# A change to a kernel

A Trainium2 kernel in Tile for eight cores. Each change is traced through the code before it is run; then its result is given, and at the end why.

## The inputs

From the reference program:

~~~python
kernel_name = 'mk_adj_ffn_d1_adj_r2_484092'
~~~

The reference program's inputs, by name, type and shape, before any split over the cores:

~~~text
x: bfloat16 [2048, 256]
adj: bfloat16 [2048, 2048]
L0_gnn_W1: bfloat16 [256, 256]
L0_gnn_b1: bfloat16 [256]
L0_gnn_W3: bfloat16 [256, 256]
L0_gnn_b3: bfloat16 [256]
L0_gnn_Wf: bfloat16 [256, 256]
L0_gnn_bf: bfloat16 [256]
L0_ffn_gate_w: bfloat16 [256, 8]
L0_ffn_W1: bfloat16 [8, 256, 1024]
L0_ffn_W2: bfloat16 [8, 1024, 256]
L0_ffn_W3: bfloat16 [8, 256, 1024]
~~~

## The kernel

This version passes the check below.

~~~python
from contextlib import ExitStack
from concourse import mybir
import concourse.bass as bass
from concourse import dve_ops
from concourse.libnrt import PhysicalAddress, get_dma_mask_from_physical, logical_to_physical_core_id
from concourse.masks import make_identity
BF = mybir.dt.bfloat16
I32 = mybir.dt.int32
FP = mybir.dt.float16
F32 = mybir.dt.float32
U32 = mybir.dt.uint32
AF = mybir.ActivationFunctionType
OP = mybir.AluOpType
ET = mybir.EngineType
GROUPS = [list(range(8))]
def input_shard_spec():
    return {"adj": (("core_a", "core_b", "hbm"), None), "x": (("core_a", "core_b", "hbm"), None),
            "L0_ffn_W1": (None, None, "hbm"), "L0_ffn_W3": (None, None, "hbm"), "L0_ffn_W2": (None, "hbm", None)}
def after(tc, late, early, why):
    tc.add_manual_dep(late.ins, early.ins.name, mybir.DependencyInfo(mybir.DependencyClass.Sync, mybir.DependencyReason.DATA), reason=why)
def core(arm, rank):
    return logical_to_physical_core_id(arm.logical - arm.logical % 8 + rank, arm.node_id_4, trn_type="TRN2")
def lanes(src, dst):
    return get_dma_mask_from_physical(src, dst)
def kernel(tc, ins, outs):
    nc = tc.nc
    pid = nc.sync.partition_id()
    with tc.sbuf_pool(name="const", bufs=1) as cp, tc.sbuf_pool(name="work", bufs=1) as wp:
        adjs = [cp.tile([128, 2, 512], BF, name=f"adj{c}") for c in range(4)]
        av = ins["adj"].rearrange("(a p) (c j) -> c p a j", p=128, c=4)
        w1 = cp.tile([128, 2, 256], BF, name="w1")
        w3 = cp.tile([128, 2, 256], BF, name="w3")
        wf = cp.tile([128, 2, 256], BF, name="wf")
        xo = cp.tile([128, 2, 256], BF, name="xo")
        bias = cp.tile([128, 3, 2], BF, name="bias")
        bfr = cp.tile([1, 256], BF, name="bfr")
        gw = cp.tile([128, 2, 8], BF, name="gw")
        W1 = [cp.tile([128, 2, 512], BF, name=f"fw1_{e}") for e in range(8)]
        W3 = [cp.tile([128, 2, 512], BF, name=f"fw3_{e}") for e in range(8)]
        W2 = [cp.tile([128, 4, 256], BF, name=f"fw2_{e}") for e in range(8)]
        def load_weights(lo, hi, behind):
            for w in range(lo, hi):
                e = w // 3
                t, nm = ((W1[e], "L0_ffn_W1"), (W3[e], "L0_ffn_W3"), (W2[e], "L0_ffn_W2"))[w % 3]
                after(tc, nc.sync.dma_start(out=t[:], in_=ins[nm][e].rearrange("(k p) h -> p k h", p=128)), behind, "weights behind the exchange")
        ident = cp.tile([128, 128], BF, name="ident")
        eps = cp.tile([128, 1], F32, name="eps")
        nhalf = cp.tile([128, 1], F32, name="nhalf")
        onesr = cp.tile([1, 128], BF, name="onesr")
        avg = cp.tile([128, 128], BF, name="avg")
        dum = cp.tile([128, 512], BF, name="dum")
        scr = cp.tile([1, 8], F32, name="scr")
        kc = cp.tile([1, 4], I32, name="kc")
        scrp = cp.tile([1, 8], F32, name="scrp")
        biasf = cp.tile([128, 3, 2], F32, name="biasf")
        gwc = cp.tile([128, 2, 8], F32, name="gwc")
        adjT = [cp.tile([128, 4, 256], BF, name=f"adjT{c}") for c in range(4)]
        gwb = cp.tile([128, 2, 2, 8], BF, name="gwb")
        x1 = cp.tile([128, 2, 256], F32, name="x1")
        xn2 = cp.tile([128, 2, 256], FP, name="xn2")
        io4 = cp.tile([128, 2, 2, 8], F32, name="io4")
        ioS = cp.tile([128, 512], FP, name="ioS")
        oh = [cp.tile([128, 512], BF, name=f"oh{i}") for i in range(2)]
        pw = [cp.tile([128, 768], FP, name=f"pw{i}") for i in range(2)]
        pwl = [cp.tile([128, 256], FP, name=f"pwl{i}") for i in range(2)]
        pwt = [cp.tile([128, 512], FP, name=f"pwt{i}") for i in range(2)]
        idf = cp.tile([128, 128], FP, name="idf")
        xs = [cp.tile([128, 2, 768], BF, name=f"xs{s}") for s in range(2)]
        ct = [cp.tile([128, 16], I32, name=f"ct{s}") for s in range(2)]
        xr = [[cp.tile([128, 2, 256], BF, name=f"xr{s}_{e}") for e in range(8)] for s in range(2)]
        ys = [cp.tile([128, 2, 768], BF, name=f"ys{s}") for s in range(2)]
        yq = cp.tile([128, 2, 512], BF, name="yq")
        yT = cp.tile([128, 4, 256], BF, name="yT")
        pwT = cp.tile([128, 4, 256], FP, name="pwT")
        ohs = [cp.tile([128, 512], BF, name=f"ohs{i}") for i in range(2)]
        pw7 = cp.tile([128, 2, 256], FP, name="pw7")
        y7 = cp.tile([128, 2, 256], BF, name="y7")
        h15 = cp.tile([128, 4, 256], BF, name="h15")
        yo = [cp.tile([128, 2, 256], BF, name=f"yo{e}") for e in range(7)]
        tri = cp.tile([128, 128], BF, name="tri")
        ones = cp.tile([128, 128], BF, name="ones")
        oa = [cp.tile([128, 8, 256], BF, name=f"oa{i}") for i in range(2)]
        ob = [cp.tile([128, 256], BF, name=f"ob{i}") for i in range(2)]
        ua = [cp.tile([128, 8, 256], FP, name=f"ua{s}") for s in range(2)]
        ga = [cp.tile([128, 8, 256], FP, name=f"ga{s}") for s in range(2)]
        u = [wp.tile([128, 256], FP, name=f"u{s}") for s in range(2)]
        g = [wp.tile([128, 256], FP, name=f"g{s}") for s in range(2)]
        def swap(stack, dst, src, stream):
            cc = stack.enter_context(tc.collective(replica_groups=GROUPS, shared_outs=dst, sems=1, stream=stream))
            def send():
                for arm in tc.SwitchCoreId([ET.Pool], n=512):
                    to = core(arm, (arm.logical % 8) ^ 1)
                    pa = PhysicalAddress.from_phys(to)
                    mask = lanes(arm.pa.phys, to)
                    for d, s in zip(dst, src):
                        cc.remote_dma(d, s, remote_sem=cc.sems[0], pid=pa.pnc, routing_id=pa.rid, dma_engine_mask=mask)
                    cc.wait_inc(cc.sems[0], len(dst) * bin(lanes(to, arm.pa.phys)).count("1"), acquire=list(dst))
            return send
        order = {ET.PE, ET.Activation, ET.DVE, ET.SP, ET.Pool}
        yr = [cp.tile([128, 2, 256], BF, name=f"yr{b}") for b in range(4)]
        with tc.psum_pool(name="ps", bufs=2) as ps, tc.manual_schedule(engines=order):
            nc.sync.dma_start(out=xo[:], in_=ins["x"].rearrange("(k p) d -> p k d", p=128))
            nc.sync.dma_start(out=w1[:], in_=ins["L0_gnn_W1"].rearrange("(k p) h -> p k h", p=128))
            for c in range(4):
                nc.sync.dma_start(out=adjs[c][:], in_=av[c])
            nc.vector.memset(scr[:], 0.0)
            nc.vector.memset(dum[:], 0.0)
            nc.scalar.activation(scr[:], scr[:], AF.Sqrt)
            nc.vector.memset(eps[:], 1e-5)
            nc.vector.memset(nhalf[:], -0.5)
            nc.vector.memset(onesr[:], 1.0)
            nc.vector.memset(ones[:], 1.0)
            nc.vector.memset(avg[:], 1.0 / 256)
            make_identity(nc, ident[:])
            it = dict(allow_small_or_imprecise_dtypes=True)
            nc.gpsimd.iota(io4[:], [[0, 2], [0, 2], [1, 8]], base=0, channel_multiplier=0, **it)
            nc.gpsimd.iota(ioS[:], [[1, 512]], base=0, channel_multiplier=0, **it)
            for j, v in enumerate((1, 2, 256, 264)):
                nc.gpsimd.memset(kc[:, j:j + 1], v)
            nc.gpsimd.affine_select(out=tri[:], in_=ones[:], pattern=[[1, 128]], compare_op=OP.is_gt, fill=0.0, base=0, channel_multiplier=-1)
            def load_small(behind):
                small = [nc.sync.dma_start(out=w3[:], in_=ins["L0_gnn_W3"].rearrange("(k p) h -> p k h", p=128))]
                for i, nm in enumerate(("L0_gnn_b1", "L0_gnn_b3", "L0_gnn_bf")):
                    small.append(nc.sync.dma_start(out=bias[:, i, :], in_=ins[nm].rearrange("(k p) -> p k", p=128)))
                small.append(nc.sync.dma_start(out=gw[:], in_=ins["L0_ffn_gate_w"].rearrange("(k p) e -> p k e", p=128)))
                small.append(nc.sync.dma_start(out=bfr[:], in_=ins["L0_gnn_bf"].rearrange("(o n) -> o n", o=1)))
                small.append(nc.sync.dma_start(out=wf[:], in_=ins["L0_gnn_Wf"].rearrange("(k p) h -> p k h", p=128)))
                for d in small:
                    after(tc, d, behind, "small weights behind u")
            def warm(n, w=512):
                for _ in range(n):
                    wm = ps.tile([128, 512], F32, name="wm", tag="B", bufs=3)
                    nc.tensor.matmul(wm[:, 0:w], dum[:, 0:128], dum[:, 0:w], start=True, stop=True)
            def warmf(n):
                for _ in range(n):
                    wm = ps.tile([128, 512], F32, name="wf", tag="A", bufs=3)
                    nc.tensor.matmul(wm[:], dum[:, 0:128], dum[:], start=True, stop=True)
            def adj_tr(c):
                tp = ps.tile([128, 4, 256], BF, name="tp", tag="B" if c == 3 else "A", bufs=3)
                for k in range(4):
                    for a in range(2):
                        nc.tensor.transpose(tp[:, k, a * 128:(a + 1) * 128], adjs[c][:, a, k * 128:(k + 1) * 128], ident[:])
                (nc.vector.tensor_copy if c % 2 else nc.scalar.copy)(adjT[c][:], tp[:])
            def spread(dst, src, stream):
                with tc.collective(replica_groups=GROUPS, shared_outs=[dst[0][:], dst[1][:]], sems=2) as cc:
                    for i in range(2):
                        cc.remote_dma_broadcast_einops(dst[i][:], src[i][:], remote_sem=cc.sems[i], repeat="R p f -> S p R f")
                    for i in range(2):
                        cc.wait_inc(cc.sems[i], 16, acquire=[dst[i][:]])
                        nc.gpsimd.memset(scrp[:], 0.0)
            def adj_mm(src, done):
                a = [[ps.tile([128, 128], F32, name=f"a{m}{i}", tag="A" if i else "C", bufs=3 if i else 2) for i in range(2)] for m in range(2)]
                first = None
                for s in range(2):
                    for i in range(2):
                        for m in range(2):
                            for r in range(8):
                                kt = 2 * r + s
                                mm = nc.tensor.matmul(a[m][i][:], src[s][:, r, m * 128:(m + 1) * 128], adjT[kt // 4][:, kt % 4, i * 128:(i + 1) * 128], start=(s == 0 and r == 0), stop=(s == 1 and r == 7))
                                first = first or mm
                            if s:
                                done(m, i, a[m][i])
                return first
            def relu(h, b):
                def done(m, i, a):
                    if m:
                        nc.scalar.activation(h[:, m, i * 128:(i + 1) * 128], a[:], AF.Relu, bias=biasf[:, b, m:m + 1])
                    else:
                        nc.vector.tensor_scalar(out=h[:, m, i * 128:(i + 1) * 128], in0=a[:], scalar1=biasf[:, b, m:m + 1], scalar2=0.0, op0=OP.add, op1=OP.max)
                return done
            warm(4)
            st = wp.tile([128, 2, 6], F32, name="st")
            mv = wp.tile([128, 2, 2], F32, name="mv")
            sd = wp.tile([128, 2], F32, name="sd")
            nb = wp.tile([128, 2], F32, name="nb")
            rs = wp.tile([128, 2], F32, name="rs")
            xT = wp.tile([128, 2, 2, 128], BF, name="xT")
            for i in range(2):
                tpc = ps.tile([128, 2, 128], BF, name="tpc", tag="A", bufs=3)
                for k in range(2):
                    nc.tensor.transpose(tpc[:, k, :], xo[:, i, k * 128:(k + 1) * 128], ident[:])
                nc.scalar.copy(xT[:, i, :, :], tpc[:])
                nc.vector.bn_stats(st[:, i, :], xo[:, i, :])
                nc.vector.bn_aggr(mv[:, i, :], st[:, i, :])
                nc.scalar.activation(sd[:, i:i + 1], mv[:, i, 1:2], AF.Sqrt, bias=eps[:])
            csb = ps.tile([128, 256], F32, name="csb", tag="B", bufs=3)
            for k in range(2):
                nc.tensor.matmul(csb[:], ones[:], w1[:, k, :], start=(k == 0), stop=(k == 1))
            for i in range(2):
                nc.vector.reciprocal(rs[:, i:i + 1], sd[:, i:i + 1])
                nc.vector.scalar_tensor_tensor(out=nb[:, i:i + 1], in0=mv[:, i, 0:1], scalar=-1.0, in1=rs[:, i:i + 1], op0=OP.mult, op1=OP.mult)
            ur = wp.tile([128, 2, 256], F32, name="ur")
            for i in range(2):
                up = ps.tile([128, 256], F32, name="up", tag="B", bufs=3)
                for k in range(2):
                    nc.tensor.matmul(up[:], xT[:, i, k, :], w1[:, k, :], start=(k == 0), stop=(k == 1))
                nc.scalar.activation(ur[:, i, :], up[:], AF.Copy, scale=rs[:, i:i + 1])
                ul = nc.vector.scalar_tensor_tensor(out=u[i][:], in0=csb[:], scalar=nb[:, i:i + 1], in1=ur[:, i, :], op0=OP.mult, op1=OP.add)
            load_small(ul)
            spread(ua, u, "u")
            for b in range(2):
                nc.gpsimd.memset(oa[b][:], 0.0)
                nc.gpsimd.memset(xs[b][:, :, 512:768], 0.0)
            for b in range(4):
                nc.gpsimd.memset(yr[b][:], 0.0)
            for c in range(4):
                adj_tr(c)
            nc.vector.tensor_copy(biasf[:], bias[:])
            h1T = wp.tile([128, 2, 256], FP, name="h1T")
            relu1 = relu(h1T, 0)
            def gpart(i):
                gp = ps.tile([128, 256], F32, name="gp", tag="B", bufs=3)
                for k in range(2):
                    nc.tensor.matmul(gp[:], h1T[:, k, i * 128:(i + 1) * 128], w3[:, k, :], start=(k == 0), stop=(k == 1))
                nc.scalar.copy(g[i][:], gp[:])
            def done1(m, i, a):
                relu1(m, i, a)
                if i and not m:
                    gpart(0)
            f1 = adj_mm(ua, done1)
            load_weights(0, 2, f1)
            gm = ps.tile([128, 8], F32, name="gm", tag="B", bufs=3)
            for k in range(2):
                nc.tensor.matmul(gm[:], avg[:], gw[:, k, :], start=(k == 0), stop=(k == 1))
            warmf(1)
            gpart(1)
            for k in range(2):
                nc.vector.tensor_sub(gwc[:, k, :], gw[:, k, :], gm[:])
            spread(ga, g, "g")
            zp = [ps.tile([128, 256], F32, name=f"zp{i}", tag="B", bufs=3) for i in range(2)]
            for i in range(2):
                nc.tensor.matmul(zp[i][:], onesr[:], bfr[:], start=True, stop=False)
            warmf(4)
            nc.vector.tensor_copy(gwb[:, :, 0, :], gwc[:])
            nc.vector.tensor_sub(gwb[:, :, 1, :], gwc[:], gwb[:, :, 0, :])
            nc.scalar.activation(scr[:], scr[:], AF.Silu)
            lp = ps.tile([128, 2, 8], F32, name="lp", tag="B", bufs=3)
            for i in range(2):
                for k in range(2):
                    for j in range(2):
                        nc.tensor.matmul(lp[:, i, :], xT[:, i, k, :], gwb[:, k, j, :], start=(i == 0 and k == 0 and j == 0), stop=False)
            nc.gpsimd.memset(h15[:], 0.0)
            nc.vector.memset(ys[0][:], 0.0)
            nc.vector.tensor_copy(idf[:], ident[:])
            for i in range(2):
                nc.vector.memset(pw[i][:, 512:768], 0.0)
            for e in range(7):
                nc.vector.memset(yo[e][:], 0.0)
            ENG = {"pe": nc.tensor, "act": nc.scalar, "dve": nc.vector}
            num = {n: [[eng.alloc_register(f"n_{n}_{s}_{e}") for e in range(8)] for s in range(2)] for n, eng in ENG.items()}
            why = "prefix sums of counts that add up to 512"
            off = {}
            shp = [[nc.tensor.shape_register(8 * s + e) for e in range(8)] for s in range(2)]
            sha, shv = ([[(eng.shape_register(16 * s + 2 * e), eng.shape_register(16 * s + 2 * e + 1)) for e in range(8)] for s in range(2)] for eng in (nc.scalar, nc.vector))
            kr = {}
            for n, eng in ENG.items():
                kr[n] = [eng.alloc_register(f"k_{n}_{j}") for j in range(4)]
                eng.load(kr[n], kc[0:1, :])
            h2T = wp.tile([128, 2, 256], FP, name="h2T")
            f2 = adj_mm(ga, relu(h2T, 1))
            load_weights(2, 14, f2)
            ttT = wp.tile([128, 2, 256], FP, name="ttT")
            tt = wp.tile([128, 2, 256], F32, name="tt")
            zt = [ps.tile([128, 2, 128], F32, name=f"zt{i}", tag="C", bufs=2) for i in range(2)]
            for i in range(2):
                for m in range(2):
                    for k in range(2):
                        nc.tensor.matmul(zt[i][:, m, :], wf[:, k, m * 128:(m + 1) * 128], h2T[:, k, i * 128:(i + 1) * 128], start=(k == 0), stop=(k == 1))
                for m in range(2):
                    nc.scalar.activation(ttT[:, m, i * 128:(i + 1) * 128], zt[i][:, m, :], AF.Tanh, bias=biasf[:, 2, m:m + 1])
                for k in range(2):
                    nc.tensor.matmul(zp[i][:], h2T[:, k, i * 128:(i + 1) * 128], wf[:, k, :], start=False, stop=(k == 1))
                nc.scalar.activation(tt[:, i, :], zp[i][:], AF.Tanh)
            for i in range(2):
                for k in range(2):
                    for j in range(2):
                        nc.tensor.matmul(lp[:, i, :], ttT[:, k, i * 128:(i + 1) * 128], gwb[:, k, j, :], start=False, stop=(i == 1 and k == 1 and j == 1))
            warmf(4)
            mx = wp.tile([128, 2, 8], F32, name="mx")
            ix = wp.tile([128, 2, 8], U32, name="ix")
            sq2 = wp.tile([128, 2], F32, name="sq2")
            nm2 = wp.tile([128, 2], F32, name="nm2")
            x1c = wp.tile([128, 2, 256], F32, name="x1c")
            ve2 = wp.tile([128, 2], F32, name="ve2")
            rsd = wp.tile([128, 2], F32, name="rsd")
            junk = wp.tile([128, 256], F32, name="junk")
            nc.vector.tensor_add(x1[:, 0, :], tt[:, 0, :], xo[:, 0, :])
            nc.gpsimd.tensor_add(x1[:, 1, :], tt[:, 1, :], xo[:, 1, :])
            for i in range(2):
                nc.vector.max(mx[:, i, :], lp[:, i, :])
            for i in range(2):
                nc.vector.max_index(ix[:, i, :], mx[:, i, :], lp[:, i, :])
            cmp = wp.tile([128, 2, 2, 16], BF, name="cmp")
            ixb = ix[:, :, 0:2].unsqueeze(3).broadcast_to([128, 2, 2, 8])
            nc.vector.tensor_tensor(out=cmp[:, :, :, 0:8], in0=io4[:], in1=ixb, op=OP.is_equal)
            nc.vector.tensor_tensor(out=cmp[:, :, :, 8:16], in0=io4[:], in1=ixb, op=OP.is_gt)
            sel = wp.tile([128, 2, 16], BF, name="sel")
            nc.vector.tensor_add(sel[:], cmp[:, :, 0, :], cmp[:, :, 1, :])
            for i in range(2):
                nc.scalar.activation(junk[:], x1[:, i, :], AF.Identity, scale=-1.0 / 256, accum_out=nm2[:, i:i + 1])
                nc.scalar.activation(junk[:], x1[:, i, :], AF.Square, bias=nm2[:, i:i + 1], accum_out=sq2[:, i:i + 1])
                nc.scalar.activation(x1c[:, i, :], x1[:, i, :], AF.Identity, bias=nm2[:, i:i + 1])
            for i in range(2):
                nc.gpsimd.tensor_scalar(out=ve2[:, i:i + 1], in0=sq2[:, i:i + 1], scalar1=1.0 / 256, scalar2=1e-5, op0=OP.mult, op1=OP.add)
                nc.gpsimd.tensor_tensor(out=rsd[:, i:i + 1], in0=ve2[:, i:i + 1], in1=nhalf[:], op=OP.pow)
                nc.scalar.activation(xn2[:, i, :], x1c[:, i, :], AF.Copy, scale=rsd[:, i:i + 1])
            ltb = sel[:, :, 8:16]
            rkp = ps.tile([128, 2, 8], F32, name="rkp", tag="B", bufs=3)
            for i in range(2):
                if i:
                    nc.tensor.matmul(rkp[:, 1, :], ones[:], sel[:, 0, 0:8], start=True, stop=False)
                nc.tensor.matmul(rkp[:, i, :], tri[:], sel[:, i, 0:8], start=(i == 0), stop=False)
                nc.tensor.matmul(rkp[:, i, :], ones[:], ltb[:, 0, :], start=False, stop=False)
                nc.tensor.matmul(rkp[:, i, :], ones[:], ltb[:, 1, :], start=False, stop=True)
            cbp = ps.tile([128, 16], F32, name="cbp", tag="B", bufs=3)
            for i in range(2):
                nc.tensor.matmul(cbp[:], ones[:], sel[:, i, :], start=(i == 0), stop=(i == 1))
            warmf(3)
            t4 = wp.tile([128, 2, 2, 8], F32, name="t4")
            nc.vector.tensor_tensor(out=t4[:], in0=cmp[:, :, :, 0:8], in1=rkp[:].unsqueeze(2).broadcast_to([128, 2, 2, 8]), op=OP.mult)
            slot = wp.tile([128, 2, 2], F32, name="slot")
            nc.vector.reduce_sum(out=slot[:], in_=t4[:], axis=mybir.AxisListType.X)
            df = wp.tile([128, 2], F32, name="df")
            nc.vector.tensor_sub(df[:], mx[:, :, 0], mx[:, :, 1])
            for i in range(2):
                nc.vector.tensor_scalar(out=oh[i][:], in0=ioS[:], scalar1=slot[:, i, 0:1], scalar2=None, op0=OP.is_equal)
            for i in range(2):
                nc.vector.scalar_tensor_tensor(out=ohs[i][:], in0=ioS[:], scalar=slot[:, i, 1:2], in1=oh[i][:], op0=OP.is_equal, op1=OP.add)
                if i == 0:
                    nc.vector.tensor_mul(df[:], df[:], rsd[:])
            nc.vector.tensor_scalar(out=ct[0][:, 0:8], in0=cbp[:, 0:8], scalar1=1.0, scalar2=None, op0=OP.max)
            nc.vector.tensor_copy(ct[0][:, 8:16], cbp[:, 8:16])
            th = wp.tile([128, 2], F32, name="th")
            w1s = wp.tile([128, 2], F32, name="w1s")
            nc.scalar.activation(th[:], df[:], AF.Tanh, scale=0.5)
            def counts(s, names=("pe", "act", "dve")):
                for n in names:
                    eng = ENG[n]
                    r = num[n][s]
                    one, two, wa, wb = kr[n]
                    eng.load(r, ct[s][0:1, 0:8])
                    if n == "pe":
                        for q in range(2):
                            eng.move_shape(shp[s][4 * q:4 * q + 4], [[(one, v), (one, one), (one, one), (one, one)] for v in r[4 * q:4 * q + 4]])
                    else:
                        sh = sha if n == "act" else shv
                        for q in range(4):
                            eng.move_shape([*sh[s][2 * q], *sh[s][2 * q + 1]], [[(one, v), (w, two), (one, one), (one, one)] for v in r[2 * q:2 * q + 2] for w in (wa, wb)])
                    if n == "dve":
                        off["dve", s] = offsets(s, ET.DVE)
            def offsets(s, et):
                return nc.values_load_multi_w_load_instructions(ct[s][0:1, 8:16], engines=[et], min_val=0, max_val=512, skip_runtime_bounds_check_because=why)[1]
            nc.vector.tensor_scalar(out=w1s[:], in0=th[:], scalar1=-0.5, scalar2=0.5, op0=OP.mult, op1=OP.add)
            xp = [ps.tile([128, 512], F32, name=f"xp{k}", tag="C", bufs=2) for k in range(2)]
            for i in range(2):
                for k in range(2):
                    nc.tensor.matmul(xp[k][:], xn2[:, i, k * 128:(k + 1) * 128], ohs[i][:], start=(i == 0), stop=(i == 1))
            counts(0, ("pe",))
            for q in range(2):
                nc.scalar.copy(xs[0][:, 0, q * 256:(q + 1) * 256], xp[0][:, q * 256:(q + 1) * 256])
                lastx = nc.vector.tensor_copy(xs[0][:, 1, q * 256:(q + 1) * 256], xp[1][:, q * 256:(q + 1) * 256])
            load_weights(14, 24, lastx)
            for i in range(2):
                nc.scalar.activation(pwt[i][:], ohs[i][:], AF.Copy, scale=w1s[:, i:i + 1])
            counts(0, ("act", "dve"))
            def dyn(t, s):
                return t.shape_from_register(s)
            def region(b):
                s, e = blocks[b]
                if e:
                    n, eng = ("dve", nc.vector) if b < 3 else ("pool", nc.gpsimd)
                    eng.tensor_copy(xr[s][e][:], xs[s][:, :, bass.ds(off[n, s][e], 256)])
            hT = {}
            def pq(b, js=(0, 1)):
                s, e = blocks[b]
                rhs = xr[s][e][:] if e else xs[s][:, :, 0:256]
                if b not in hT:
                    hT[b] = wp.tile([128, 4, 256], BF, name="hT", tag="hT", bufs=4) if b < 15 else h15
                sa, sv = sha[s][e], shv[s][e]
                for j in js:
                    pp = ps.tile([128, 2, 256], F32, name="pp", tag="A", bufs=3)
                    qq = ps.tile([128, 2, 256], F32, name="qq", tag="B", bufs=3)
                    for t, W in ((pp, W1), (qq, W3)):
                        for a in range(2):
                            h = 2 * j + a
                            for k in range(2):
                                nc.tensor.matmul(dyn(t[:, a, :], shp[s][e]), W[e][:, k, h * 128:(h + 1) * 128], dyn(rhs[:, k, :], shp[s][e]), start=(k == 0), stop=(k == 1))
                    sl = wp.tile([128, 2, 264], F32, name="sl", tag="sl", bufs=4)
                    nc.scalar.activation(dyn(sl[:, :, 0:256], sa[1]), dyn(pp[:], sa[0]), AF.Silu)
                    nc.vector.custom_op(dve_ops.TENSOR_MUL_SAT, out=dyn(hT[b][:, 2 * j:2 * j + 2, :], sv[0]), in0=dyn(qq[:], sv[0]), in1=dyn(sl[:, :, 0:256], sv[1]), s0=3.0e38, s1=-3.0e38)
            def down(b):
                s, e = blocks[b]
                yp = ps.tile([128, 2, 256], F32, name="yp", tag="C", bufs=2)
                for k in range(2):
                    for h in range(4):
                        nc.tensor.matmul(dyn(yp[:, k, :], shp[s][e]), W2[e][:, h, k * 128:(k + 1) * 128], dyn(hT[b][:, h, :], shp[s][e]), start=(h == 0), stop=(h == 3))
                nc.scalar.activation(dyn(landing(b)[:], sha[s][e][0]), dyn(yp[:], sha[s][e][0]), AF.Copy)
            def landing(b):
                s, e = blocks[b]
                return yr[b % 4] if s else yo[e]
            def pack(b):
                s, e = blocks[b]
                nc.vector.tensor_copy(ys[s][:, :, bass.ds(off["dve", s][e], 256)], landing(b)[:])
            def turn(y, yt, first):
                for q in range(2):
                    for s in range(2):
                        for k in range(2):
                            c = 2 * q + s
                            nc.tensor.matmul(yt[q][:, s, k * 128:(k + 1) * 128], y[:, k, c * 128:(c + 1) * 128], ident[:], start=(first and s == 0 and k == 0), stop=(not first and s == 1 and k == 1))
            blocks = [(0, e) for e in range(3)] + [(1, e) for e in range(8)] + [(0, e) for e in range(3, 8)]
            def mix2(i, q):
                nc.vector.scalar_tensor_tensor(out=pw[i][:, 256 * q:256 * q + 256], in0=oh[i][:, 256 * q:256 * q + 256], scalar=th[:, i:i + 1], in1=pwt[i][:, 256 * q:256 * q + 256], op0=OP.mult, op1=OP.add)
            def weigh(dst, src, evac):
                tw = ps.tile([128, 2, 256], FP, name="tw", tag="C", bufs=2)
                for s in range(2):
                    for i in range(2):
                        nc.tensor.transpose(tw[:, s, i * 128:(i + 1) * 128], src[i][:, s * 128:(s + 1) * 128], idf[:])
                evac(dst, tw[:])
            def weigh_half(q):
                weigh(pwT[:, 2 * q:2 * q + 2, :], [t[:, 256 * q:256 * q + 256] for t in pw], nc.vector.tensor_copy)
            def regions(lo, hi):
                for b in range(lo, hi):
                    region(b)
            def cut_last():
                for i in range(2):
                    nc.vector.tensor_copy(pwl[i][:], pw[i][:, bass.ds(off["dve", 0][7], 256)])
            beside = {0: [(mix2, 0, 0), (mix2, 1, 0)], 2: [(mix2, 0, 1), (mix2, 1, 1), (weigh_half, 0)], 5: [(weigh_half, 1)], 6: [(cut_last,)], 7: [(weigh, pw7[:], pwl, nc.vector.tensor_copy), (regions, 11, 16)]}
            with ExitStack() as stack:
                send = swap(stack, [ct[1][:], xs[1][:, 0, 0:512], xs[1][:, 1, 0:512]], [ct[0][:], xs[0][:, 0, 0:512], xs[0][:, 1, 0:512]], "x")
                region(1)
                send()
            warmf(2)
            off["pool", 1] = offsets(1, ET.Pool)
            off["pool", 0] = offsets(0, ET.Pool)
            def block(b):
                if b == 3:
                    counts(1)
                pq(b)
                if b == 0:
                    region(2)
                if b >= 2:
                    down(b - 2)
                if 3 <= b < 14:
                    pack(b - 3)
                for f, *a in beside.get(b, ()):
                    f(*a)
            regions(3, 11)
            for b in range(11):
                block(b)
            with ExitStack() as stack:
                send = swap(stack, [yq[:, 0, :], yq[:, 1, :]], [ys[1][:, 0, 0:512], ys[1][:, 1, 0:512]], "y")
                block(11)
                block(12)
                pack(10)
                send()
            pq(13)
            down(11)
            pack(11)
            pq(14)
            down(12)
            pack(12)
            pq(15, (0,))
            down(13)
            pack(13)
            down(14)
            pack(14)
            pq(15, (1,))
            yt = [ps.tile([128, 2, 256], F32, name="yt", tag=tag, bufs=3) for tag in ("A", "B")]
            turn(yq, yt, True)
            turn(ys[0], yt, False)
            yd = [ps.tile([128, 256], F32, name=f"yd{t}", tag="C", bufs=2) for t in range(2)]
            for t in range(2):
                for h in range(4):
                    nc.tensor.matmul(yd[t][:], h15[:, h, t * 128:(t + 1) * 128], W2[7][:, h, :], start=(h == 0), stop=(h == 3))
            nc.scalar.copy(yT[:, 0:2, :], yt[0][:])
            nc.vector.tensor_copy(yT[:, 2:4, :], yt[1][:])
            nc.scalar.copy(y7[:, 0, :], yd[0][:])
            nc.vector.tensor_copy(y7[:, 1, :], yd[1][:])
            op = [ps.tile([128, 256], F32, name=f"op{i}", tag="A", bufs=3) for i in range(2)]
            for i in range(2):
                for s in range(4):
                    nc.tensor.matmul(op[i][:], pwT[:, s, i * 128:(i + 1) * 128], yT[:, s, :], start=(s == 0), stop=False)
                for t in range(2):
                    nc.tensor.matmul(op[i][:], pw7[:, t, i * 128:(i + 1) * 128], y7[:, t, :], start=False, stop=(t == 1))
                nc.vector.tensor_add(ob[i][:], op[i][:], x1[:, i, :])
        parts = ((0, 0, 32), (0, 32, 64), (0, 64, 128), (1, 0, 64), (1, 64, 128))
        with tc.collective(replica_groups=GROUPS, shared_outs=[oa[0][:], oa[1][:]], sems=5, stream="last") as cc:
            for arm in tc.SwitchCoreId([ET.Pool], n=512):
                r = arm.logical % 8
                if r:
                    to = core(arm, 0)
                    pa = PhysicalAddress.from_phys(to)
                    for j, (i, lo, hi) in enumerate(parts):
                        cc.remote_dma(oa[i][lo:hi, r, :], ob[i][lo:hi, :], remote_sem=cc.sems[j], pid=pa.pnc, routing_id=pa.rid, dma_engine_mask=lanes(arm.pa.phys, to))
                else:
                    tot = sum(bin(lanes(core(arm, q), arm.pa.phys)).count("1") for q in range(1, 8))
                    cc.wait_entry_barrier(synchronizes=[oa[0][:], oa[1][:]])
                    for j, (i, lo, hi) in enumerate(parts):
                        cc.wait_inc(cc.sems[j], tot, acquire=[oa[i][lo:hi, :, :]])
                        nc.gpsimd.memset(scrp[:], 0.0)
        ov = outs[0].rearrange("(r a p) d -> a p r d", r=8, p=128)
        with tc.manual_schedule(engines={ET.SP, ET.Activation}):
            for i in range(2):
                nc.scalar.dma_start(out=ov[i][:, 0, :], in_=ob[i][:])
            with tc.If(pid == 0):
                for i, lo, hi in parts:
                    nc.sync.dma_start(out=ov[i][lo:hi, 1:8, :], in_=oa[i][lo:hi, 1:8, :])
~~~

## The check

Each version is built for the chip and then run in the instruction-level simulator with its race detector on. The run must end, and the outputs must be finite and agree with the reference within bounds. A version can fail by a data race, a semaphore race, a deadlock, NaN or inf, wrong values, a read of memory that it has not written, or a refusal by the build. The simulator fills memory that was never written with NaN and refuses most reads of bytes that still belong to an earlier tile. Tile gives a tile its slot at its first write; tiles of one tag take their slots in the order in which the code first writes them, while other ready work may be reordered; a deadlock over slots is found when the kernel is built.

## Change 1, to the kernel above

~~~diff
--- before.py
+++ after.py
@@ -61,8 +61,7 @@
         io4 = cp.tile([128, 2, 2, 8], F32, name="io4")
         ioS = cp.tile([128, 512], FP, name="ioS")
         oh = [cp.tile([128, 512], BF, name=f"oh{i}") for i in range(2)]
-        pw = [cp.tile([128, 768], FP, name=f"pw{i}") for i in range(2)]
-        pwl = [cp.tile([128, 256], FP, name=f"pwl{i}") for i in range(2)]
+        pw = [cp.tile([128, 512], FP, name=f"pw{i}") for i in range(2)]
         pwt = [cp.tile([128, 512], FP, name=f"pwt{i}") for i in range(2)]
         idf = cp.tile([128, 128], FP, name="idf")
         xs = [cp.tile([128, 2, 768], BF, name=f"xs{s}") for s in range(2)]
@@ -70,12 +69,11 @@
         xr = [[cp.tile([128, 2, 256], BF, name=f"xr{s}_{e}") for e in range(8)] for s in range(2)]
         ys = [cp.tile([128, 2, 768], BF, name=f"ys{s}") for s in range(2)]
         yq = cp.tile([128, 2, 512], BF, name="yq")
-        yT = cp.tile([128, 4, 256], BF, name="yT")
+        yT = [cp.tile([128, 2, 256] if q == 0 else [128, 1, 256], BF, name=f"yT{q}") for q in range(3)]
         pwT = cp.tile([128, 4, 256], FP, name="pwT")
         ohs = [cp.tile([128, 512], BF, name=f"ohs{i}") for i in range(2)]
-        pw7 = cp.tile([128, 2, 256], FP, name="pw7")
-        y7 = cp.tile([128, 2, 256], BF, name="y7")
-        h15 = cp.tile([128, 4, 256], BF, name="h15")
+        h15 = cp.tile([128, 4, 768], BF, name="h15")
+        sl15 = [cp.tile([128, 2, 264], F32, name=f"sl15_{j}") for j in range(2)]
         yo = [cp.tile([128, 2, 256], BF, name=f"yo{e}") for e in range(7)]
         tri = cp.tile([128, 128], BF, name="tri")
         ones = cp.tile([128, 128], BF, name="ones")
@@ -240,10 +238,10 @@
                     for j in range(2):
                         nc.tensor.matmul(lp[:, i, :], xT[:, i, k, :], gwb[:, k, j, :], start=(i == 0 and k == 0 and j == 0), stop=False)
             nc.gpsimd.memset(h15[:], 0.0)
+            for j in range(2):
+                nc.vector.memset(sl15[j][:], 0.0)
             nc.vector.memset(ys[0][:], 0.0)
             nc.vector.tensor_copy(idf[:], ident[:])
-            for i in range(2):
-                nc.vector.memset(pw[i][:, 512:768], 0.0)
             for e in range(7):
                 nc.vector.memset(yo[e][:], 0.0)
             ENG = {"pe": nc.tensor, "act": nc.scalar, "dve": nc.vector}
@@ -374,8 +372,8 @@
             def pq(b, js=(0, 1)):
                 s, e = blocks[b]
                 rhs = xr[s][e][:] if e else xs[s][:, :, 0:256]
-                if b not in hT:
-                    hT[b] = wp.tile([128, 4, 256], BF, name="hT", tag="hT", bufs=4) if b < 15 else h15
+                if b < 15 and b not in hT:
+                    hT[b] = wp.tile([128, 4, 256], BF, name="hT", tag="hT", bufs=4)
                 sa, sv = sha[s][e], shv[s][e]
                 for j in js:
                     pp = ps.tile([128, 2, 256], F32, name="pp", tag="A", bufs=3)
@@ -385,9 +383,12 @@
                             h = 2 * j + a
                             for k in range(2):
                                 nc.tensor.matmul(dyn(t[:, a, :], shp[s][e]), W[e][:, k, h * 128:(h + 1) * 128], dyn(rhs[:, k, :], shp[s][e]), start=(k == 0), stop=(k == 1))
-                    sl = wp.tile([128, 2, 264], F32, name="sl", tag="sl", bufs=4)
+                    sl = wp.tile([128, 2, 264], F32, name="sl", tag="sl", bufs=4) if b < 15 else sl15[j]
                     nc.scalar.activation(dyn(sl[:, :, 0:256], sa[1]), dyn(pp[:], sa[0]), AF.Silu)
-                    nc.vector.custom_op(dve_ops.TENSOR_MUL_SAT, out=dyn(hT[b][:, 2 * j:2 * j + 2, :], sv[0]), in0=dyn(qq[:], sv[0]), in1=dyn(sl[:, :, 0:256], sv[1]), s0=3.0e38, s1=-3.0e38)
+                    if b == 15:
+                        nc.vector.tensor_tensor(out=h15[:, 2 * j:2 * j + 2, bass.ds(off["dve", 0][7], 256)], in0=qq[:], in1=sl[:, :, 0:256], op=OP.mult)
+                    else:
+                        nc.vector.custom_op(dve_ops.TENSOR_MUL_SAT, out=dyn(hT[b][:, 2 * j:2 * j + 2, :], sv[0]), in0=dyn(qq[:], sv[0]), in1=dyn(sl[:, :, 0:256], sv[1]), s0=3.0e38, s1=-3.0e38)
             def down(b):
                 s, e = blocks[b]
                 yp = ps.tile([128, 2, 256], F32, name="yp", tag="C", bufs=2)
@@ -401,12 +402,10 @@
             def pack(b):
                 s, e = blocks[b]
                 nc.vector.tensor_copy(ys[s][:, :, bass.ds(off["dve", s][e], 256)], landing(b)[:])
-            def turn(y, yt, first):
-                for q in range(2):
-                    for s in range(2):
-                        for k in range(2):
-                            c = 2 * q + s
-                            nc.tensor.matmul(yt[q][:, s, k * 128:(k + 1) * 128], y[:, k, c * 128:(c + 1) * 128], ident[:], start=(first and s == 0 and k == 0), stop=(not first and s == 1 and k == 1))
+            def turn(y, first):
+                for c in range(4):
+                    for k in range(2):
+                        nc.tensor.matmul(slab(c)[:, k * 128:(k + 1) * 128], y[:, k, c * 128:(c + 1) * 128], ident[:], start=(first and c != 1 and k == 0), stop=(not first and c == 1 and k == 1))
             blocks = [(0, e) for e in range(3)] + [(1, e) for e in range(8)] + [(0, e) for e in range(3, 8)]
             def mix2(i, q):
                 nc.vector.scalar_tensor_tensor(out=pw[i][:, 256 * q:256 * q + 256], in0=oh[i][:, 256 * q:256 * q + 256], scalar=th[:, i:i + 1], in1=pwt[i][:, 256 * q:256 * q + 256], op0=OP.mult, op1=OP.add)
@@ -421,10 +420,7 @@
             def regions(lo, hi):
                 for b in range(lo, hi):
                     region(b)
-            def cut_last():
-                for i in range(2):
-                    nc.vector.tensor_copy(pwl[i][:], pw[i][:, bass.ds(off["dve", 0][7], 256)])
-            beside = {0: [(mix2, 0, 0), (mix2, 1, 0)], 2: [(mix2, 0, 1), (mix2, 1, 1), (weigh_half, 0)], 5: [(weigh_half, 1)], 6: [(cut_last,)], 7: [(weigh, pw7[:], pwl, nc.vector.tensor_copy), (regions, 11, 16)]}
+            beside = {0: [(mix2, 0, 0), (mix2, 1, 0)], 2: [(mix2, 0, 1), (mix2, 1, 1), (weigh_half, 0)], 5: [(weigh_half, 1)], 7: [(regions, 11, 16)]}
             with ExitStack() as stack:
                 send = swap(stack, [ct[1][:], xs[1][:, 0, 0:512], xs[1][:, 1, 0:512]], [ct[0][:], xs[0][:, 0, 0:512], xs[0][:, 1, 0:512]], "x")
                 region(1)
@@ -465,23 +461,22 @@
             down(14)
             pack(14)
             pq(15, (1,))
-            yt = [ps.tile([128, 2, 256], F32, name="yt", tag=tag, bufs=3) for tag in ("A", "B")]
-            turn(yq, yt, True)
-            turn(ys[0], yt, False)
-            yd = [ps.tile([128, 256], F32, name=f"yd{t}", tag="C", bufs=2) for t in range(2)]
+            yt = [ps.tile([128, 2, 256], F32, name="yt0", tag="A", bufs=3)] + [ps.tile([128, 1, 256], F32, name=f"yt{q}", tag="B", bufs=3) for q in (1, 2)]
+            def slab(c):
+                return yt[0][:, c, :] if c < 2 else yt[c - 1][:, 0, :]
+            turn(yq, True)
+            turn(ys[0], False)
             for t in range(2):
                 for h in range(4):
-                    nc.tensor.matmul(yd[t][:], h15[:, h, t * 128:(t + 1) * 128], W2[7][:, h, :], start=(h == 0), stop=(h == 3))
-            nc.scalar.copy(yT[:, 0:2, :], yt[0][:])
-            nc.vector.tensor_copy(yT[:, 2:4, :], yt[1][:])
-            nc.scalar.copy(y7[:, 0, :], yd[0][:])
-            nc.vector.tensor_copy(y7[:, 1, :], yd[1][:])
+                    nc.tensor.matmul(yt[1 + t][:, 0, :], h15[:, h, 256 + 128 * t:384 + 128 * t], W2[7][:, h, :], start=False, stop=(h == 3))
+            nc.scalar.copy(yT[0][:], yt[0][:])
+            nc.vector.tensor_copy(yT[1][:], yt[1][:])
+            nc.scalar.copy(yT[2][:], yt[2][:])
             op = [ps.tile([128, 256], F32, name=f"op{i}", tag="A", bufs=3) for i in range(2)]
-            for i in range(2):
-                for s in range(4):
-                    nc.tensor.matmul(op[i][:], pwT[:, s, i * 128:(i + 1) * 128], yT[:, s, :], start=(s == 0), stop=False)
-                for t in range(2):
-                    nc.tensor.matmul(op[i][:], pw7[:, t, i * 128:(i + 1) * 128], y7[:, t, :], start=False, stop=(t == 1))
+            for s in range(4):
+                for i in range(2):
+                    nc.tensor.matmul(op[i][:], pwT[:, s, i * 128:(i + 1) * 128], yT[0][:, s, :] if s < 2 else yT[s - 1][:, 0, :], start=(s == 0), stop=(s == 3))
+            for i in range(2):
                 nc.vector.tensor_add(ob[i][:], op[i][:], x1[:, i, :])
         parts = ((0, 0, 32), (0, 32, 64), (0, 64, 128), (1, 0, 64), (1, 64, 128))
         with tc.collective(replica_groups=GROUPS, shared_outs=[oa[0][:], oa[1][:]], sems=5, stream="last") as cc:
~~~

### Trace

1. The hunks, in order.
- Tiles: `pw` shrinks from 768 to 512 columns. `pwl`, `pw7` and `y7` go. `yT` becomes three tiles. `h15` grows to [128, 4, 768]. `sl15`, two F32 [128, 2, 264] tiles, is new.
- Setup: `sl15` is zeroed on DVE, and the memsets of `pw[i][:, 512:768]` go.
- `pq`: `hT` serves only b < 15. For b == 15, `sl` is `sl15[j]`, and a plain `tensor_tensor` over 256 columns replaces the register-shaped custom op. Its output goes to `h15` at `off["dve", 0][7]`.
- `turn` writes through `slab(c)`, with new start and stop flags. `cut_last` and the `pw7` weigh leave `beside`.
- Tail: one `yt` tile has tag A and two have tag B. The `h15` matmuls accumulate into `yt[1]` and `yt[2]`, and `op` uses four slabs.

2. Space. The growth is 4096 (`h15`) plus 4224 (`sl15`). The savings are 1024 (`pw`), 1024 (`pwl`), 1024 (`pw7`) and 1024 (`y7`), while `yT` stays at 2048 in all. The net is +4224 bytes per partition. Adding up the named tiles gives about 194 KB before and 198 KB after, against roughly 213,000 usable bytes. The margin is wide enough, so no refusal comes from here.

3. Names and closures. `turn` calls `slab`, which is defined further down but before `turn(yq, True)` runs. `yt` is also bound by then. `pwl` and `cut_last` have no reader left. With `pw` at 512, `mix2` writes 0:256 and 256:512, and `weigh_half` reads the same halves. Nothing reads 512:768 of `pw` any more, because `cut_last` was its only reader.

4. The indices of `h15`. `blocks[15]` is (0, 7). With sorted slots summing to 512 and at most 256 tokens for one expert, `off[7]` is 512 minus its count, hence between 256 and 512. The write covers off..off+255, so the last column is at most 767, inside 768. The reads take 256..383 and 384..511, all zeroed by `nc.gpsimd.memset(h15[:], 0.0)` or written by block 15. With a count of 64, offset 448 gives real columns 448..511, which are the right slots for `yt[2]`. The indexing holds.

5. `sl15`. The activation writes `dyn(sl[:, :, 0:256], sa[1])`, which is count columns in each of two rows with row step 264. The remaining columns keep zero from the memset. The read `sl[:, :, 0:256]` therefore finds every byte written, with zeros after the count.

6. The other operand, `in0=qq[:]`. Who writes all 2 × 256 columns of it? The writes are
`nc.tensor.matmul(dyn(t[:, a, :], shp[s][e]), ...)`,
and `shp[0][7]` is built by `counts` as `[(one, v), ...]`, with v the count of expert 7. So only `count` columns of each half are written. A core routes 256 tokens to two experts each, which is 512 assignments over 8 experts, about 64 per expert.
 - j = 0, count 64: h = 0 writes `qq[:, 0, 0:64]`, and h = 1 writes `qq[:, 1, 0:64]`. Columns 64..255 of both halves are never written under this tile.
 - j = 1: the next `qq`, tag B, gets the same treatment with h = 2 and 3.

7. What do those columns hold? Tag B has three slots, used before by `wm`, `up`, `csb`, `gp`, `zp`, `lp`, `rkp`, `cbp` and the `qq` of earlier blocks. Each bank's columns past the count hold values from an earlier tenant. Arithmetically a finite leftover times the zero in `sl15` would be 0, which looks like the intent of zeroing `sl15`. But the check does not judge by the product: it refuses most reads of bytes that still belong to an earlier tile. The removed form read `dyn(qq[:], sv[0])`, whose shape comes from the same count, and stayed inside the written columns. Here `qq[:]` is unconditional.

8. Could a start flag fill those columns? `start=(k == 0)` for a = 0 and again for a = 1 clears has_written bits over the bank. The Trainium skill's PSUM page says that only bits are cleared and that unwritten bytes keep their old data. So nothing writes the columns after the count. Only a count of exactly 256, every token of the core choosing expert 7, would avoid the read; the drawn inputs do not suggest that on all eight cores.

9. Operand legality of the new op. One input is PSUM and one is SBUF, and the output is bf16 in SBUF at a DVE register offset. The Trainium skill's rule of at most one PSUM tensor input for VectorE holds. All operands start at partition 0. No refusal arises here.

10. Accumulation flags in the tail. `turn(yq, True)` starts `yt[0]` at c = 0, k = 0. That clears its bank, so c = 1 and the k = 1 columns find clear bits and overwrite. c = 2 and c = 3 start their own banks in `yt[1]` and `yt[2]`. The `ys[0]` pass adds, then the eight `h15` matmuls add with `start=False`. In `ys[0]`, the slots of expert 7 hold zeros, because `pack(14)` for e = 6 copies `yo[6]`, zeroed past its count, over them. The sums come out right.

11. PSUM slots. `yt0` takes A, and `yt1` and `yt2` take B. `op` takes two more of A's three, and A's earlier tenants `pp` are read by the activations before. Every tail tile waits only on work written earlier, so no slot cycle shows.

12. The reordered `op` loop. The two tiles are in different banks; `start` is at s = 0 and `stop` at s = 3 for each. `yT[s - 1]` for s = 2, 3 picks `yT[1]` and `yT[2]`. Each index has its producer copy before it.

13. Weighing. The offset write into `h15`, the flags, the space and the slots all close. The full-width read of `qq` in block 15 does not: it meets columns that block's matmuls never wrote, on every schedule, in `pq(15, (0,))`, before the tail begins. The forecast is that the simulator stops at that `tensor_tensor` with a read of bytes belonging to an earlier tile. NaN or wrong values would come only if that read were let through.

Verdict before the run: it reads memory that it has not written, or goes out of bounds (chance of passing: 6 in 100).

### Result

The version read memory that it had not written, or went out of bounds.

~~~text
concourse.bass_interp.WorkerFailure: Worker process crashed during simulation: 1 (exit code 1), 2 (exit code 1), 3 (exit code 1), 4 (exit code 1), 5 (exit code 1), 6 (exit code 1), 7 (exit code 1), 8 (exit code 1)
Worker 1 raised RuntimeError: Attempt to read data for psum tensor qq_4978 (id: 124) accessed memory that's potentially conflicting with
- tp_351 (line 137, id: 13)
- gp_446 (line 210, id: 21)
~~~

## Trying a fix

Steps 6 and 7 found this fault: `in0=qq[:]` in block 15 reads 256 columns where the matmuls write only the count. The message's tensor `qq_4978` (id 124) is that operand, and `tp_351` (id 13, line 137) and `gp_446` (id 21, line 210) are earlier tenants of tag B. The read must be bounded by the count again.

~~~diff
--- before.py
+++ after.py
@@ -74,5 +74,5 @@
         ohs = [cp.tile([128, 512], BF, name=f"ohs{i}") for i in range(2)]
         h15 = cp.tile([128, 4, 768], BF, name="h15")
-        sl15 = [cp.tile([128, 2, 264], F32, name=f"sl15_{j}") for j in range(2)]
+        h7 = cp.tile([128, 4, 256], BF, name="h7")
         yo = [cp.tile([128, 2, 256], BF, name=f"yo{e}") for e in range(7)]
         tri = cp.tile([128, 128], BF, name="tri")
@@ -239,6 +239,5 @@
                         nc.tensor.matmul(lp[:, i, :], xT[:, i, k, :], gwb[:, k, j, :], start=(i == 0 and k == 0 and j == 0), stop=False)
             nc.gpsimd.memset(h15[:], 0.0)
-            for j in range(2):
-                nc.vector.memset(sl15[j][:], 0.0)
+            nc.gpsimd.memset(h7[:], 0.0)
             nc.vector.memset(ys[0][:], 0.0)
             nc.vector.tensor_copy(idf[:], ident[:])
@@ -373,6 +372,6 @@
                 s, e = blocks[b]
                 rhs = xr[s][e][:] if e else xs[s][:, :, 0:256]
-                if b < 15 and b not in hT:
-                    hT[b] = wp.tile([128, 4, 256], BF, name="hT", tag="hT", bufs=4)
+                if b not in hT:
+                    hT[b] = wp.tile([128, 4, 256], BF, name="hT", tag="hT", bufs=4) if b < 15 else h7
                 sa, sv = sha[s][e], shv[s][e]
                 for j in js:
@@ -384,10 +383,9 @@
                             for k in range(2):
                                 nc.tensor.matmul(dyn(t[:, a, :], shp[s][e]), W[e][:, k, h * 128:(h + 1) * 128], dyn(rhs[:, k, :], shp[s][e]), start=(k == 0), stop=(k == 1))
-                    sl = wp.tile([128, 2, 264], F32, name="sl", tag="sl", bufs=4) if b < 15 else sl15[j]
+                    sl = wp.tile([128, 2, 264], F32, name="sl", tag="sl", bufs=4)
                     nc.scalar.activation(dyn(sl[:, :, 0:256], sa[1]), dyn(pp[:], sa[0]), AF.Silu)
+                    nc.vector.custom_op(dve_ops.TENSOR_MUL_SAT, out=dyn(hT[b][:, 2 * j:2 * j + 2, :], sv[0]), in0=dyn(qq[:], sv[0]), in1=dyn(sl[:, :, 0:256], sv[1]), s0=3.0e38, s1=-3.0e38)
                     if b == 15:
-                        nc.vector.tensor_tensor(out=h15[:, 2 * j:2 * j + 2, bass.ds(off["dve", 0][7], 256)], in0=qq[:], in1=sl[:, :, 0:256], op=OP.mult)
-                    else:
-                        nc.vector.custom_op(dve_ops.TENSOR_MUL_SAT, out=dyn(hT[b][:, 2 * j:2 * j + 2, :], sv[0]), in0=dyn(qq[:], sv[0]), in1=dyn(sl[:, :, 0:256], sv[1]), s0=3.0e38, s1=-3.0e38)
+                        nc.vector.tensor_copy(h15[:, 2 * j:2 * j + 2, bass.ds(off["dve", 0][7], 256)], h7[:, 2 * j:2 * j + 2, :])
             def down(b):
                 s, e = blocks[b]
~~~

The product reads and writes only the count's columns again, with row step 256 matching `h7`. The following copy reads all of `h7`, zeroed beforehand, and places it at expert 7's offset in `h15`, as `pack` does for `ys`. `h7` costs 2048 bytes and dropping `sl15` returns 4224, so space shrinks. The tail's accumulation across `yq`, `ys[0]` and `h15` has not run yet and could hide a second fault, though its flags, indices and slots hold on recount. Chance of passing: 86 in 100.

The patched version passed the check.

The run confirms that the count-sized product, followed by a full-width copy of the zeroed `h7` into `h15`, satisfies the check; the patched version was not run on a chip. The patch cures the fault and keeps the merged tail. It gives up the product's direct write into `h15` and adds a tile, a memset and two copies. No run tested one hunk alone.

## Why change 1 failed

The rule that decides the case comes from the check: most reads of bytes that still belong to an earlier tile are refused, and this `tensor_tensor`'s read is one of them, whatever the other factor is. Before the change, `dyn(qq[:], sv[0])` kept the read inside the written columns, because its shape came from the same count as the matmuls' shape.

On a chip (not run) harm is unlikely. The PSUM page of the Trainium skill says that unwritten bytes keep old data. `warm(4)` had filled all three "B" slots and later tenants are finite if the inputs are, while the other factor is the zero in `sl15`. The product is zero, so only the checker objects.

The trace in hindsight. Steps 6 to 8 decided it, and they hold. Step 10's reason is incomplete: "`pack(14)` for e = 6 copies `yo[6]`" reaches column 511 only when expert 6's offset is at least 256; otherwise the zeros there come from `nc.vector.memset(ys[0][:], 0.0)`. It also needs expert 6 to have at least one token: `ct[0][:, 0:8]` raises a count of 0 to 1, so the block of e = 6 would then compute expert 7's first slot and `pack(14)` would write that value there, in the starting kernel too. Step 7's list of "B" tenants omits `tp` and `gm`. The growth of 4224 bytes recounts correctly. The patched version keeps the offset indexing of `h15` and leaves the whole tail as the change wrote it, so its pass supports steps 4 and 10 to 12 in the simulator. It drops `sl15` and the plain `tensor_tensor`, so it does not test step 5. Step 8 rested on a guess about counts.

To carry over. When an operand sized by a shape register is replaced by a full-width one, check that every column of each input was written under that tile; zeros in the other factor do not make the read of a reused PSUM slot acceptable to the check.
